# A change to a kernel

A Trainium2 kernel in raw Bass. Each change is traced through the code before it is run; then its result is given, and at the end why.

## The inputs

The reference program's inputs, by name, type and shape:

~~~text
x: float32 [32, 64, 128]
ctx_1024: float32 [32, 64, 128]
mask_BxS2_bf1: bool [32, 64]
L0_xattn_sa_wq: float32 [128, 1024]
L0_xattn_sa_bq: float32 [1024]
L0_xattn_sa_wk: float32 [128, 1024]
L0_xattn_sa_bk: float32 [1024]
L0_xattn_sa_wv: float32 [128, 1024]
L0_xattn_sa_bv: float32 [1024]
L0_xattn_sa_wo: float32 [1024, 128]
L0_xattn_sa_bo: float32 [128]
L0_xattn_ca_wq: float32 [128, 1024]
L0_xattn_ca_bq: float32 [1024]
L0_xattn_ca_wk: float32 [128, 1024]
L0_xattn_ca_bk: float32 [1024]
L0_xattn_ca_wv: float32 [128, 1024]
L0_xattn_ca_bv: float32 [1024]
L0_xattn_ca_wo: float32 [1024, 128]
L0_xattn_ca_bo: float32 [128]
L0_xattn_ffn_w1: float32 [128, 512]
L0_xattn_ffn_b1: float32 [512]
L0_xattn_ffn_w2: float32 [512, 128]
L0_xattn_ffn_b2: float32 [128]
L0_xattn_ln1_g: float32 [128]
L0_xattn_ln1_b: float32 [128]
L0_xattn_ln2_g: float32 [128]
L0_xattn_ln2_b: float32 [128]
L0_xattn_ln3_g: float32 [128]
L0_xattn_ln3_b: float32 [128]
L1_xattn_Wq: float32 [128, 1024]
L1_xattn_Wk: float32 [128, 1024]
L1_xattn_Wv: float32 [128, 1024]
L1_xattn_Wo: float32 [1024, 128]
L1_xattn_ln_gamma: float32 [128]
L1_xattn_ln_beta: float32 [128]
~~~

## The kernel

This version passes the check below. Parts that the changes do not touch are left out, as marked.

~~~python
from contextlib import ExitStack
import numpy as np
import concourse.bass as bass
from concourse import mybir
ALU = mybir.AluOpType
ACT = mybir.ActivationFunctionType
F32 = mybir.dt.float32
F32R = mybir.dt.float32r
BF16 = mybir.dt.bfloat16
AX_X = mybir.AxisListType.X
B, S, E = 32, 64, 128
H, D = 16, 64
PAIRS = H // 2
UNITS = B // 2
CU = 2
CT = CU * 128
LAYERS = 3
N = LAYERS * UNITS
FFN = 512
FC = FFN // 128
HALF = PAIRS // 2
NEG = -1.0e30
BANKS = 4
FIRST, END = -2, N + 2
def projected(u):
    g = u // 2 + 1
    return g if g < N // 2 else None
def ffn_chunk(u):
    g = (u - 5) // 2
    return g if u % 2 and UNITS // 2 <= g < UNITS else None
def attends(u):
    return 0 <= u < N
def turns(u):
    return 0 <= u - 1 < N
def finishes(u):
    return 0 <= u - 2 < N
def rotary(u):
    return projected(u) is not None and projected(u) * 2 // UNITS == 2
def split_heads(u):
    return 2 * UNITS <= u < N
def heads_in_ring(u):
    return finishes(u) and u >= 2 * UNITS
def turned_in(u):
    return projected(u + 1) if u % 2 else projected(u)
def turn_in_step(g):
    return 2 * g - 3 if by_head(2 * g - 2) else 2 * g - 2
def by_head(u):
    return attends(u) and rotary(u)
def fills(u):
    heads = [("O", b, "A") for b in range(2)] if heads_in_ring(u) else []
    turn_in = [("T", 0, "AD")] if u % 2 == 0 and projected(u) is not None and not by_head(u) else []
    values = [("V", j, "A") for j in range(2)] if attends(u) else []
    probabilities = [("P", j, "A") for j in range(2)] if turns(u) else []
    result = [("Y", 0, "D")] if finishes(u) else []
    project = []
    if projected(u) is not None:
        name = "K" if u % 2 else "Q"
        for j in range(4):
            project.append((name + "r", j, "D") if rotary(u) else (name, j, "ADAA"[j]))
    late = u > 0 and u % UNITS == 0
    early, late = ([], values) if late else (values, [])
    next_in = [("T", 0, "AD")] if u % 2 and by_head(u + 1) else []
    if by_head(u):
        ffn = [("FT", 0, "AD")], [("F1", 0, "A"), ("F1", 1, "A")], [("F2", 0, "D")]
        into, inside, outof = ffn if ffn_chunk(u) is not None else ([], [], [])
        return project[:2] + heads + project[2:] + into + values + inside + result + probabilities + outof + next_in
    if ffn_chunk(u) is not None:
        k = len(project) // 2
        return heads + early[:1] + [("FT", 0, "AD")] + early[1:] + probabilities + project[:2] + [("F1", 0, "A")] \
            + project[2:k] + [("F1", 1, "D")] + project[k:] + [("F2", 0, "D")] + result + late + next_in
    if u % 2:
        return heads + early + probabilities + project + result
    k = len(project) // 2
    return heads + turn_in + early + probabilities + project[:k] + result + project[k:] + late
class Tally:
    def __init__(self, events):
        self.events = {u: [tuple(e) for e in events(u)] for u in range(FIRST, END)}
    def before(self, u):
        return sum(len(self.events[v]) for v in range(FIRST, u))
    def at(self, u, *event):
        return self.before(u) + self.events[u].index(event) + 1
FILL = Tally(lambda u: [(n, j) for n, j, _ in fills(u)])
EMPTY_A = Tally(lambda u: [(n, j) for n, j, who in fills(u) if "A" in who])
EMPTY_D = Tally(lambda u: [(n, j) for n, j, who in fills(u) if "D" in who])
ALL_FILLS = [(u, n, j, who) for u in range(FIRST, END) for n, j, who in fills(u)]
SCORED = Tally(lambda u: [()] if attends(u) else [])
SHIFTED = Tally(lambda u: [(0,), (1,)] if attends(u) and not by_head(u) else [])
EXPED = Tally(lambda u: [(0,), (1,)] if attends(u) else [])
NORMED = Tally(lambda u: [(0,), (1,)] if attends(u) else [])
WEIGHTED = Tally(lambda u: [()] if finishes(u) and not heads_in_ring(u) else [])
HEADED = Tally(lambda u: [(0,), (1,)] if finishes(u) and not heads_in_ring(u) else [])
def by_vector(u):
    return u == END - 1
def vector_steps(u):
    softmax = [("sum",), ("recip",)] + ([] if split_heads(u) else [("rinv",)]) if attends(u) else []
    ffn = [("fstat", 0), ("fstat", 1), ("fmv", 0), ("fmv", 1), ("fgain", 0), ("fgain", 1)] if ffn_chunk(u) is not None else []
    ffn_out = [("fout", 0), ("fout", 1)] if ffn_chunk(u - 1) is not None else []
    result = [("stat",), ("mv",)] if finishes(u) else []
    quick = [("gain",), ("out",)] if by_vector(u) else []
    maxima = ([("max", 0)] if split_heads(u) else [("max", 0), ("max", 1)]) if attends(u) else []
    if by_head(u):
        return maxima + ([] if split_heads(u) else [("eighth",)]) + result + ffn + ffn_out + softmax
    return maxima + softmax + ffn + result + ffn_out + quick
VSTEP = Tally(vector_steps)
LN_STEPS = ["eps", "rstd", "mr", "scaled", "norm", "gain"]
def residual_steps(u):
    return [("rbias",), ("rbo",), ("res",)] if finishes(u) and u - 2 < 2 * UNITS else []
PSTEP = Tally(lambda u: residual_steps(u)
              + ([("fres",)] if ffn_chunk(u) is not None else [])
              + ([(n, 0) for n in (LN_STEPS[:2] if by_vector(u) else LN_STEPS + ["out"])] if finishes(u) else [])
              + ([("feps",), ("frstd",)] if ffn_chunk(u) is not None else []))
ROTATED = Tally(lambda u: [(n, j) for n, j, _ in fills(u) if n[1:] == "r"])
def vector_order(u):
    emptied = [("empty", at) for at, (_, _, who) in enumerate(fills(u)) if "D" in who]
    if not attends(u):
        return (emptied[:1] + [("weights", 0), ("weights", 1)] + emptied[1:]) if u < 0 else emptied
    before = [("norm", u - 1, 0), ("norm", u - 1, 1)] if by_head(u - 1) else []
    ffn_out = [("fout", 0)] if ffn_chunk(u - 1) is not None else []
    if by_head(u):
        return [("max", 0)] + ([] if split_heads(u) else [("max", 1)]) + [("weights", 0)] + emptied[:4] + before + emptied[4:] \
            + ffn_out + [("sum", 0)]
    head = [("max", 0)] + ([] if split_heads(u) else [("max", 1)]) + before + [("shift", 0), ("shift", 1), ("weights", 0)]
    n = 1 if u % 2 == 0 and projected(u) is not None or ffn_chunk(u) is not None else 0
    return head + emptied[:n] + [("sum", 0)] + emptied[n:n + 1] + [("norm", u, 0)] + emptied[n + 1:n + 2] \
        + [("norm", u, 1)] + emptied[n + 2:] + ffn_out
def build(nc, a, out):
    ctx = ExitStack()
    with ctx:
        def sb(name, shape, dt=F32):
            return ctx.enter_context(nc.sbuf_tensor(name, shape, dt))
        def psum(name):
            return ctx.enter_context(nc.psum_tensor(name, [128, 512], F32))
        def sem(name):
            return ctx.enter_context(nc.semaphore(name))
        X = sb("X", [128, UNITS, E])
        C = sb("C", [128, UNITS, E])
        xT_hi = sb("xT_hi", [128, 2, CU, 3 * S], F32R)
        xT_lo = sb("xT_lo", [128, 2, CU, 3 * S], F32R)
        cT_hi = sb("cT_hi", [128, UNITS // CU, CU, 3 * S], F32R)
        cT_lo = sb("cT_lo", [128, UNITS // CU, CU, 3 * S], F32R)
        w_raw = [sb(f"w{n}_raw", [128, H * D]) for n in "qkv"]
        w_hi = [sb(f"w{n}_hi", [128, H * D], F32R) for n in "qkv"]
# ... lines 143 to 163 left out
        vv = sb("vv", [128, 2, 2, PAIRS, D])
        probs = sb("probs", [128, 2, H, S])
        probsT = sb("probsT", [128, 2, 512])
        headsT = sb("headsT", [128, PAIRS, 2, S])
# ... lines 168 to 192 left out
        ps_a = ctx.enter_context(nc.psum_tensor("ps_a", [128, 4, 512], F32))
# ... lines 194 to 212 left out
        bvwo_read = sem("bvwo_read")
        filled = sem("filled")
        act_emptied = sem("act_emptied")
        dve_emptied = sem("dve_emptied")
        scored = sem("scored")
        shifted = sem("shifted")
        exped = sem("exped")
        normed = sem("normed")
        weighted = sem("weighted")
        headed = sem("headed")
# ... lines 223 to 229 left out
        def weight(layer, which):
            return a[prefix[layer] + (("w" if layer < 2 else "W") + which)]
        def rows(ap):
            return ap.partition_broadcast(128)
        N_CONST = 2
        EYES, CAUSAL, W1_SPLIT = 4, 7, 9
        READY = 4
        FIRST_MASKED, FIRST_VALID, MASKED, VALID, OTHER_VALID, FOLD = 2, 5, 7, 10, 13, 17
        def parts_ready(layer, n):
            return layer + (2 if n == 0 else 1)
        def new_weights(u, after_input=False):
            if u < 0:
                return {(-2, False): (0, 0), (-2, True): (0, 1), (-1, False): (0, 2)}.get((u, after_input))
            if not after_input and UNITS - 3 <= u <= 2 * UNITS and u % UNITS in (13, 14, 0):
                return (u + 3) // UNITS, {13: 0, 14: 1, 0: 2}[u % UNITS]
            return None
        def inputs_of(g):
            layer, place = g * CU // UNITS, g % (UNITS // CU)
            x = (xT_hi[:, g % 2, :, :], xT_lo[:, g % 2, :, :])
            return x, (cT_hi[:, place, :, :], cT_lo[:, place, :, :]) if layer else x
        def by_unit(columns):
            return columns.rearrange("e (u t) -> e u t", u=CU)
        def turned(j):
            a, b = (turn[:, j % 2, k, :].rearrange("d (h t) -> d h t", h=2) for k in range(2))
            return a, b[:, ::-1, :]
        def ring(u, at):
            return ps_p[(FILL.before(u) + at) % BANKS]
        def head_bank(u, b):
            return ring(u, head_at(u) + b) if heads_in_ring(u) else ps_a[:, 2 + b, :]
        def head_at(u):
            return [n for n, _, _ in fills(u)].index("O")
        @block.sync
        def _(sp):
# ... lines 263 to 282 left out
            sp.dma_start(C[:, :, :], context).then_inc(late_loaded, 16)
            result = out.rearrange("(u b) s e -> (b s) u e", b=2)
            for u in range(1, END + 1):
                if u in (1, UNITS + 1):
# ... lines 287 to 290 left out
                if u == UNITS + 3:
                    sp.wait_ge(filled, FILL.at(UNITS + 1, "Y", 0))
                    sp.dma_start(wo[:, 0, :, :], weight(2, "o").rearrange("(p r) e -> r p e", r=128)).then_inc(wo_loaded, 16)
                done = u - 3
                if 2 * UNITS <= done < N:
# ... lines 296 to 299 left out
                    v = done % 2
                    sp.dma_start(result[:, done % UNITS:done % UNITS + 1, :], y_out[:, v:v + 1, :]).then_inc(stored[v], 16)
            for v in range(2):
                sp.wait_ge(stored[v], 16 * UNITS // 2)
        @block.tensor
        def _(pe):
            mm = nc.tensor.matmul
            def split_product(dst, w, x):
                mm(dst, w[0], x[0], start=True, stop=False)
                mm(dst, w[0], x[1], start=False, stop=False)
                return mm(dst, w[1], x[0], start=False, stop=True)
            def scores(u):
                par, v, layer = u // 2 % 2, u % 2, u // UNITS
                if by_head(u - 1):
                    pe.wait_ge(exped, EXPED.before(u))
                elif SHIFTED.before(u):
                    pe.wait_ge(shifted, SHIFTED.before(u))
                if layer == 2 and v == 0:
                    pe.wait_ge(rotated, ROTATED.before(u))
                elif v == 0:
                    pe.wait_ge(act_emptied, EMPTY_A.at(u - 1, "K", 3))
                    pe.wait_ge(dve_emptied, EMPTY_D.at(u - 1, "K", 1))
                if layer == 2:
                    if u == 2 * UNITS:
                        pe.wait_ge(setup_dve, FOLD)
                        pe.wait_ge(headed, HEADED.before(u))
                    for i in range(4):
                        for b in range(2):
# ... lines 328 to 341 left out
                    return
                for h in range(2):
                    for b in range(2):
                        of = slice(64 * h, 64 * h + 64)
                        m = mask[of, 0 if layer == 0 else 1, u % UNITS, b:b + 1, :]
                        mm(ps_a[64 * b:64 * b + 64, h ^ b, :], eye_bf[of, of], m.broadcast_to([64, 8, S]),
                           start=True, stop=False, skip_group_check=True)
                for p in range(PAIRS):
                    for h in range(2):
                        for b in range(2):
                            t = (2 * v + b) * S
                            of = slice(64 * h, 64 * h + 64)
                            last = mm(ps_a[64 * b:64 * b + 64, h ^ b, 64 * p:64 * p + 64],
                                      qT[of, par, p, t:t + S], kT[of, par, p, t:t + S],
                                      start=False, stop=True, skip_group_check=True)
                last.then_inc(scored, 1)
            def weight_values(u):
                w, last = u - 2, None
                pe.wait_ge(act_emptied, EMPTY_A.at(u - 1, "P", 1))
                if heads_in_ring(u):
                    for b in range(2):
                        bank_free(u, head_at(u) + b)
                for p in range(PAIRS):
                    for g in range(2):
                        for b in range(2):
                            c = g ^ b
                            of = slice(64 * g, 64 * g + 64)
                            q = 128 * (p % HALF) + 64 * b
                            before, last = last, mm(head_bank(u, b)[64 * c:64 * c + 64, 64 * p:64 * p + 64],
                                      vv[of, w % 2, c, p, :], probsT[of, p // HALF, q:q + 64],
                                      start=True, stop=True, skip_group_check=True)
                if heads_in_ring(u):
                    before.then_inc(filled, 1)
                    last.then_inc(filled, 1)
                else:
                    last.then_inc(weighted, 1)
            def bank_free(u, at):
                n = FILL.before(u) + at
                if n >= BANKS:
                    was_u, was_name, was_j, who = ALL_FILLS[n - BANKS]
                    if "A" in who:
                        pe.wait_ge(act_emptied, EMPTY_A.at(was_u, was_name, was_j))
                    if "D" in who:
                        pe.wait_ge(dve_emptied, EMPTY_D.at(was_u, was_name, was_j))
            def fill(u, at, name, j):
                bank = ring(u, at)
                bank_free(u, at)
                if name == "T":
                    g = turned_in(u)
                    layer, first = g * CU // UNITS, g * CU % UNITS
                    if layer == 0:
                        pe.wait_ge([first_x_loaded, second_x_loaded][g] if g < 2 else x_loaded, 16)
                    elif layer == 1:
                        pe.wait_ge(late_loaded, 32)
                        pe.wait_ge(pool_step, PSTEP.at(g * CU + 1 - UNITS + 2, "out", 0))
                    else:
                        pe.wait_ge(dve_step, VSTEP.at(g * CU + 6 - UNITS, "fout", 1))
                    for k in range(CU):
                        last = nc.tensor.transpose(bank[:, 128 * k:128 * k + 128], X[:, first + k, :], eye[:, :])
                    for k in range(CU if layer == 1 else 0):
                        last = nc.tensor.transpose(bank[:, CT + 128 * k:CT + 128 * k + 128], C[:, first + k, :], eye[:, :])
                elif name == "V":
                    if j == 0 and u % UNITS == 0:
                        pe.wait_ge(w_ready[2], parts_ready(u // UNITS, 2))
                    g, layer = u // 2, u // UNITS
                    if layer < 2:
                        pe.wait_ge(repeated, g + 1)
                    x = [s[:, u % 2, S * j:S * j + 2 * S] for s in inputs_of(g)[1]]
                    w = [s[:, :].rearrange("e (p h d) -> e p h d", h=2, d=D)[:, :, j, :] for s in (w_hi[2], w_lo[2])]
                    mm(bank[:, :], x[0], w[0], start=True, stop=False)
                    mm(bank[:, :], x[0], w[1], start=False, stop=False)
                    last = mm(bank[:, :], x[1], w[0], start=False, stop=True)
                elif name == "P":
                    pe.wait_ge(normed, NORMED.at(u - 1, j))
                    for pp in range(HALF):
                        at_head = 2 * (HALF * j + pp)
                        last = nc.tensor.transpose(bank[:, 128 * pp:128 * pp + 128],
                                                   probs[:, (u - 1) % 2, at_head:at_head + 2, :].rearrange("q h k -> q (h k)"),
                                                   eye[:, :])
                elif name[0] in "QK":
                    n_w = "QK".index(name[0])
                    g = projected(u)
                    x = [s[:, :, 0:2 * S] for s in inputs_of(g)[n_w]]
                    if j == 0:
                        pe.wait_ge(act_emptied, EMPTY_A.at(turn_in_step(g), "T", 0))
                        pe.wait_ge(dve_emptied, EMPTY_D.at(turn_in_step(g), "T", 0))
                        if g * CU % UNITS == 0:
                            pe.wait_ge(w_ready[n_w], parts_ready(g * CU // UNITS, n_w) - (1 if name == "Q" and g == 0 else 0))
                    if (name, j, g) == ("Q", 2, 0):
                        pe.wait_ge(w_ready[0], 2)
                    for k in range(2):
                        of = slice(256 * j + k, 256 * j + 256, 2) if name[1:] == "r" else slice(128 * (2 * j + k), 128 * (2 * j + k) + 128)
                        last = split_product(by_unit(bank[:, CT * k:CT * k + CT]),
                                             [s[:, of] for s in (w_hi[n_w], w_lo[n_w])], x)
                elif name == "Y":
                    if heads_in_ring(u):
                        pe.wait_ge(act_emptied, EMPTY_A.at(u, "O", 1))
                    else:
                        pe.wait_ge(headed, HEADED.at(u, 1))
# ... lines 441 to 443 left out
                    for p in range(PAIRS):
                        last = mm(bank[:, 0:E], headsT[:, p, :, :].rearrange("r b q -> r (b q)"), wo[:, layer % 2, p, :],
                                  start=(p == 0), stop=(p == PAIRS - 1))
                elif name == "FT":
                    pe.wait_ge(pool_step, PSTEP.at(u - 2, "out", 0))
                    for v in range(2):
                        k = (u - 5 + v) % 4
                        last = nc.tensor.transpose(bank[:, 128 * v:128 * v + 128], x2[:, k, :], eye[:, :])
                elif name == "F1":
                    if j == 0:
                        pe.wait_ge(setup_pool, W1_SPLIT)
                        pe.wait_ge(act_emptied, EMPTY_A.at(u, "FT", 0))
                        pe.wait_ge(dve_emptied, EMPTY_D.at(u, "FT", 0))
                    for k in range(2):
# ... lines 458 to 461 left out
                else:
                    if by_head(u):
                        pe.wait_ge(act_emptied, EMPTY_A.at(u, "F1", 1))
                    else:
                        pe.wait_ge(act_emptied, EMPTY_A.at(u, "F1", 0))
                        pe.wait_ge(dve_emptied, EMPTY_D.at(u, "F1", 1))
                    for v in range(2):
                        for c in range(FC):
                            last = mm(bank[:, E * v:E * v + E], hT[:, c, 128 * v:128 * v + 128], w2[:, c, :],
                                      start=(c == 0), stop=(c == FC - 1))
                last.then_inc(filled, 1)
            def bias_of_values():
                pe.wait_ge(bv_folded, 2)
                for layer in range(2):
                    last = mm(ps_a[:, 2 + layer, 0:E], ones, turn[:, layer, :, :].rearrange("r h d -> r (h d)")[:, 0:E],
                              start=True, stop=True)
                    last.then_inc(bvwo_done, 1)
            def keep_clock(n):
                for _ in range(n):
                    mm(ps_a[:, 0, 0:128], eye[:, :], eye[:, :], start=True, stop=True)
            pe.wait_ge(setup_pool, EYES)
            keep_clock(2)
            for u in range(FIRST, END):
# ... lines 485 to 488 left out
                if u == 2:
                    pe.wait_ge(bvwo_read, 2)
                if finishes(u) and not heads_in_ring(u):
                    weight_values(u)
                for at, (name, j, _) in enumerate(fills(u)):
                    if (name, j) == ("O", 0):
                        weight_values(u)
                    elif name != "O":
                        fill(u, at, name, j)
                    if u == FIRST and name == "T":
                        keep_clock(4)
                if u == 1:
                    bias_of_values()
        @block.scalar
        def _(act):
            def empty(u, at, name, j):
                bank = ring(u, at)
                act.wait_ge(filled, FILL.before(u) + at + 1)
                if name == "O":
                    ins = nc.scalar.activation(headsT[:, :, j, :], bank[:, :].rearrange("r (p q) -> r p q", q=S), ACT.Copy)
                elif name == "T":
                    g = turned_in(u)
                    for k, (hi, _) in enumerate(inputs_of(g)[:2 if g * CU // UNITS == 1 else 1]):
                        ins = nc.scalar.activation(hi[:, :, 0:2 * S], by_unit(bank[:, CT * k:CT * k + CT]), ACT.Copy)
                elif name == "FT":
                    ins = nc.scalar.activation(x2T_hi[:, :], bank[:, 0:CT], ACT.Copy)
                elif name == "V":
                    ins = nc.scalar.activation(vv[:, u % 2, j, :, :].rearrange("k p d -> k (p d)"), bank[:, :], ACT.Copy)
                elif name == "P":
                    ins = nc.scalar.activation(probsT[:, j, :], bank[:, :], ACT.Copy)
                elif name in ("Q", "K"):
                    g = projected(u)
                    to, bias = (qT, bq) if name == "Q" else (kT, bk)
                    for k in range(2):
                        p = 2 * j + k
                        ins = nc.scalar.activation(to[:, g % 2, p, :], bank[:, CT * k:CT * k + CT], ACT.Identity,
                                                   bias=bias[:, g * CU // UNITS, p:p + 1])
                elif name == "F1":
                    for k in range(2):
                        c = 2 * j + k
                        ins = nc.scalar.activation(hT[:, c, :], bank[:, CT * k:CT * k + CT], ACT.Relu,
                                                   bias=b1[:, c:c + 1])
                ins.then_inc(act_emptied, 1)
            def heads_out(u):
                act.wait_ge(weighted, WEIGHTED.at(u))
                for b in range(2):
                    nc.scalar.activation(headsT[:, :, b, :], head_bank(u, b).rearrange("r (p q) -> r p q", q=S), ACT.Copy)\
                      .then_inc(headed, 1)
            def exponentials(u, j):
                if by_head(u):
                    act.wait_ge(dve_step, VSTEP.at(u, "max", 0) if split_heads(u) else VSTEP.at(u, "eighth"))
                    for n in range(8 * j, 8 * j + 8):
                        if split_heads(u):
                            scale, bank, k = 1.0, n % 4, n // 4
                            at = 4 * bank + k
                        else:
                            scale, bank, k = float(D) ** -0.5, n % 2, n // 2
                            at = PAIRS * bank + k
                        ins = nc.scalar.activation(probs[:, u % 2, n, :], ps_a[:, bank, 64 * k:64 * k + 64], ACT.Exp,
                                                   bias=top[:, at:at + 1], scale=scale)
                    ins.then_inc(exped, 1)
                    return
                act.wait_ge(shifted, SHIFTED.at(u, j))
                if split_heads(u):
                    p = probs[:, u % 2, :, :].rearrange("q (f m) k -> q m f k", m=4)[:, 2 * j:2 * j + 2, :, :]
                    nc.scalar.activation(p, p, ACT.Exp).then_inc(exped, 1)
                    return
                p = probs[:, u % 2, j::2, :]
                nc.scalar.activation(p, p, ACT.Exp, scale=float(D) ** -0.5).then_inc(exped, 1)
            def split_high(u, after_input=False):
                if new_weights(u, after_input) is None:
                    return
                layer, n = new_weights(u, after_input)
                if (layer, n) == (0, 0):
                    act.wait_ge(half_loaded, 16)
                    nc.scalar.activation(w_hi[0][:, 0:H * D // 2], w_raw[0][:, 0:H * D // 2], ACT.Copy).then_inc(w_hi_ready[0], 1)
                    act.wait_ge(w_loaded[0], 16)
                    nc.scalar.activation(w_hi[0][:, H * D // 2:H * D], w_raw[0][:, H * D // 2:H * D], ACT.Copy)\
                      .then_inc(w_hi_ready[0], 1)
                    return
                act.wait_ge(w_loaded[n], 16 * (layer + 1))
                if layer:
                    act.wait_ge(filled, FILL.before(u))
                ins = nc.scalar.activation(w_hi[n][:, :], w_raw[n][:, :], ACT.Copy)
                ins.then_inc(w_hi_ready[n], 1)
            for u in range(FIRST, END):
                if u != FIRST:
                    split_high(u)
                if u == 2:
                    act.wait_ge(const_loaded, 16 * N_CONST)
                if finishes(u) and not heads_in_ring(u):
                    heads_out(u)
                waiting = list(range(2)) if attends(u) else []
                if by_head(u):
                    for at, (name, j, who) in enumerate(fills(u)):
                        if "A" not in who:
                            continue
                        while waiting and ((name, j) == ("V", 0) or (name, j) == ("O", 0) and len(waiting) == 2):
                            exponentials(u, waiting.pop(0))
                        empty(u, at, name, j)
                    continue
                for at, (name, j, who) in enumerate(fills(u)):
                    if "A" not in who:
                        continue
                    if waiting and name not in ("O", "T"):
                        exponentials(u, waiting.pop(0))
                    empty(u, at, name, j)
                    if name == "T":
                        if u == FIRST:
                            split_high(u)
                        split_high(u, after_input=True)
                        if u == -2:
                            act.wait_ge(first_loaded, 16)
                for j in waiting:
                    exponentials(u, j)
        @block.vector
        def _(dve):
            V = nc.vector
            def empty(u, at):
                name, j, _ = fills(u)[at]
                bank = ring(u, at)
                if name[1:] == "r":
                    if j >= 2:
                        dve.wait_ge(rotated, ROTATED.at(u, name, j - 2))
                    elif ROTATED.before(u):
                        dve.wait_ge(rotated, ROTATED.before(u))
                if name in ("T", "FT"):
                    dve.wait_ge(act_emptied, EMPTY_A.at(u, name, j))
                else:
                    dve.wait_ge(filled, FILL.before(u) + at + 1)
                if name == "T":
                    g = turned_in(u)
                    for k, (hi, lo) in enumerate(inputs_of(g)[:2 if g * CU // UNITS == 1 else 1]):
                        ins = V.tensor_tensor(lo[:, :, 0:2 * S], by_unit(bank[:, CT * k:CT * k + CT]),
                                              hi[:, :, 0:2 * S].bitcast(F32), ALU.subtract)
                elif name == "FT":
                    ins = V.tensor_tensor(x2T_lo[:, :], bank[:, 0:CT], x2T_hi[:, :].bitcast(F32), ALU.subtract)
                elif name in ("Q", "K"):
                    g = projected(u)
                    to, bias = (qT, bq) if name == "Q" else (kT, bk)
                    for k in range(2):
                        p = 2 * j + k
                        ins = V.tensor_scalar(to[:, g % 2, p, :], bank[:, CT * k:CT * k + CT],
                                              bias[:, g * CU // UNITS, p:p + 1], None, ALU.add)
                elif name[1:] == "r":
                    ins = V.tensor_tensor(turn[:, j % 2, :, :].rearrange("d a (h b t) -> d a h b t", h=2, t=S),
                                          bank[:, None, :].broadcast_to([128, 2, 512])
                                          .rearrange("d a (h b t) -> d a h b t", h=2, t=S),
                                          rope[:, "QK".index(name[0]), :, None, :].broadcast_to([128, 4, 4, S])
                                          .rearrange("d (a h) b t -> d a h b t", a=2), ALU.mult)
                elif name == "F1":
                    for k in range(2):
                        c = 2 + k
                        ins = V.tensor_scalar(hT[:, c, :], bank[:, CT * k:CT * k + CT], b1[:, c:c + 1], 0.0,
                                              ALU.add, ALU.max)
                elif name == "F2":
                    dve.wait_ge(pool_step, PSTEP.at(u, "fres"))
                    ins = V.tensor_tensor(fz[:, :, :], bank[:, 0:2 * E].rearrange("t (v e) -> t v e", v=2),
                                          fres[:, :, :], ALU.add)
                elif name == "Y":
                    add, unit = res[:, None, :], (u - 2) % UNITS
                    if residual_steps(u):
                        dve.wait_ge(pool_step, PSTEP.at(u, "res"))
                    else:
                        dve.wait_ge(pool_step, PSTEP.at(u - 2, "out", 0))
                        add = X[:, unit:unit + 1, :]
                    ins = V.tensor_tensor(z[:, u % 2:u % 2 + 1, :], bank[:, None, 0:E], add, ALU.add)
                ins.then_inc(dve_emptied, 1)
# ... lines 657 to 667 left out
                if name == "Y":
# ... lines 669 to 672 left out
                    if by_vector(u):
# ... lines 674 to 680 left out
                        V.scalar_tensor_tensor(y_out[:, v, :], z[:, v, :], small[:, 1:2], shift_[:, 3, :],
                                               ALU.mult, ALU.add).then_inc(dve_step, 1)
            def ffn_out(u):
                dve.wait_ge(pool_step, PSTEP.at(u - 1, "frstd"))
                for v in range(2):
                    dve.wait_ge(dve_step, VSTEP.at(u - 1, "fgain", v))
                    V.scalar_tensor_tensor(X[:, (u - 6 + v) % UNITS, :], fz[:, v, :], frstd[:, v:v + 1], shift_[:, 2, :],
                                           ALU.mult, ALU.add).then_inc(dve_step, 1)
            def score_heads(u, j):
                if split_heads(u):
                    return ps_a[:, 2 * j:2 * j + 2, 0:256].rearrange("q m (f k) -> q m f k", k=S)
                return ps_a[:, j, :].rearrange("q (p k) -> q p k", k=S)
            def maximum(u, j):
                dve.wait_ge(scored, SCORED.at(u))
                if split_heads(u):
                    V.tensor_reduce(top[:, :].rearrange("q (m f) -> q m f", m=4),
                                    ps_a[:, :, 0:256].rearrange("q m (f k) -> q m f k", k=S), AX_X, ALU.max,
                                    negate=by_head(u)).then_inc(dve_step, 1)
                else:
                    V.tensor_reduce(top[:, PAIRS * j:PAIRS * j + PAIRS], score_heads(u, j), AX_X, ALU.max)\
                     .then_inc(dve_step, 1)
                    if by_head(u) and j == 1:
                        dve.wait_ge(dve_step, VSTEP.at(u, "max", 1))
                        V.tensor_scalar(top[:, :], top[:, :], -float(D) ** -0.5, None, ALU.mult).then_inc(dve_step, 1)
            def shift(u, j):
                dve.wait_ge(dve_step, VSTEP.at(u, "max", 0 if split_heads(u) else j))
                if split_heads(u):
                    V.tensor_tensor(probs[:, u % 2, :, :].rearrange("q (f m) k -> q m f k", m=4)[:, 2 * j:2 * j + 2, :, :],
                                    score_heads(u, j),
                                    top[:, :].rearrange("q (m f) -> q m f", m=4)[:, 2 * j:2 * j + 2, :, None]
                                    .broadcast_to([128, 2, 4, S]), ALU.subtract).then_inc(shifted, 1)
                else:
                    V.tensor_tensor(probs[:, u % 2, j::2, :], score_heads(u, j),
                                    top[:, PAIRS * j:PAIRS * j + PAIRS, None].broadcast_to([128, PAIRS, S]), ALU.subtract)\
                     .then_inc(shifted, 1)
            def sums(u):
                if u == 0:
                    keys_at_all(0, slice(0, READY), FIRST_MASKED, FIRST_VALID)
                dve.wait_ge(exped, EXPED.at(u, 1))
                V.tensor_reduce(total[:, :], probs[:, u % 2, :, :], AX_X, ALU.add).then_inc(dve_step, 1)
                dve.wait_ge(dve_step, VSTEP.at(u, "sum"))
                V.reciprocal(inv[:, :], total[:, :]).then_inc(dve_step, 1)
                if split_heads(u):
                    return
                dve.wait_ge(dve_step, VSTEP.at(u, "recip"))
                unit = u % UNITS
                V.tensor_scalar(rinv[:, :], inv[:, :], valid[:, u // UNITS, unit:unit + 1], None, ALU.mult)\
                 .then_inc(dve_step, 1)
            def normalise(u, j):
                if j == 0:
                    dve.wait_ge(dve_step, VSTEP.at(u, "recip" if split_heads(u) else "rinv"))
                p = probs[:, u % 2, 8 * j:8 * j + 8, :]
                factor = inv if split_heads(u) else rinv
                V.tensor_tensor(p, p, factor[:, 8 * j:8 * j + 8, None].broadcast_to([128, 8, S]), ALU.mult)\
                 .then_inc(normed, 1)
            def split_rest(u, after_input):
                if new_weights(u, after_input) is None:
                    return
                layer, n = new_weights(u, after_input)
# ... lines 740 to 749 left out
            def masks(units, count):
                V.tensor_scalar(mask[:, 1, units, :, :], mask_u8[:, units, :, :], -NEG, NEG, ALU.mult, ALU.add)\
                 .then_inc(setup_dve, 1)
                dve.wait_ge(setup_dve, count - 1)
                n = units.stop - units.start
                V.tensor_tensor(mask[:, 0, units, :, :].rearrange("q u b k -> q (u b) k"),
                                mask[:, 1, units, :, :].rearrange("q u b k -> q (u b) k"),
                                causal[:, None, :].broadcast_to([128, 2 * n, S]), ALU.min).then_inc(setup_dve, 1)
            def keys_at_all(kind, units, masked, count):
                dve.wait_ge(setup_dve, masked)
                for b in range(2):
                    of = slice(64 * b, 64 * b + 64)
                    V.tensor_reduce(valid[of, kind, units], mask[of, kind, units, b, :], AX_X, ALU.max).then_inc(setup_dve, 1)
                dve.wait_ge(setup_dve, count - 1)
                V.tensor_scalar(valid[:, kind, units], valid[:, kind, units], NEG / 2, None, ALU.is_gt).then_inc(setup_dve, 1)
                dve.wait_ge(setup_dve, count)
            def before_m1():
                dve.wait_ge(mask_loaded, 16)
                dve.wait_ge(setup_pool, CAUSAL)
                masks(slice(0, READY), FIRST_MASKED)
            def before_2():
                dve.wait_ge(const_loaded, 16 * N_CONST)
                masks(slice(READY, UNITS), MASKED)
                for layer in range(2):
                    dve.wait_ge(bvwo_done, layer + 1)
                    V.tensor_copy(bvwo[:, layer, :], ps_a[:, 2 + layer, 0:E]).then_inc(bvwo_read, 1)
            V.memset(valid[:, 2, :], 1.0)
            for u in range(FIRST, END):
# ... lines 778 to 790 left out
                for name, *which, j in vector_order(u):
                    if name == "max":
                        maximum(u, j)
                    elif name == "shift":
                        shift(u, j)
                    elif name == "sum":
                        sums(u)
                    elif name == "norm":
                        normalise(which[0], j)
                    elif name == "fout":
                        ffn_out(u)
                    elif name == "weights":
                        split_rest(u, j == 1)
                        if u == -2 and j == 1:
                            dve.wait_ge(first_loaded, 16)
                    else:
                        empty(u, j)
        @block.gpsimd
        def _(pool):
            G = nc.gpsimd
            def chain(u, *event):
                pool.wait_ge(pool_step, PSTEP.at(u, *event))
            def settled(u, *event):
                if PSTEP.at(u, *event) > 1:
                    pool.wait_ge(pool_step, PSTEP.at(u, *event) - 1)
            def repeat(u):
                pool.wait_ge(act_emptied, EMPTY_A.at(u, "T", 0))
                pool.wait_ge(dve_emptied, EMPTY_D.at(u, "T", 0))
                for part in inputs_of(projected(u))[1]:
                    last = G.tensor_copy(part[:, :, 2 * S:3 * S], part[:, :, 0:S].bitcast(F32))
                last.then_inc(repeated, 1)
            def rotate(u, groups):
                for j in groups:
                    name, to = ("Kr", kT) if u % 2 else ("Qr", qT)
                    pool.wait_ge(dve_emptied, EMPTY_D.at(u, name, j))
                    G.tensor_tensor(to[:, projected(u) % 2, 2 * j:2 * j + 2, :], *turned(j), ALU.add).then_inc(rotated, 1)
            def residual(u):
                layer, unit = (u - 2) // UNITS, (u - 2) % UNITS
                if u > 2:
                    pool.wait_ge(dve_emptied, EMPTY_D.at(u - 1, "Y", 0))
                settled(u, "rbias")
                G.tensor_tensor(zn[:, :], bvwo[:, layer, :], valid[:, layer, unit:unit + 1].broadcast_to([128, E]), ALU.mult)\
                 .then_inc(pool_step, 1)
                chain(u, "rbias")
                G.tensor_tensor(zn[:, :], zn[:, :], bo[:, layer, :], ALU.add).then_inc(pool_step, 1)
                chain(u, "rbo")
                G.tensor_tensor(res[:, :], zn[:, :], X[:, unit, :], ALU.add).then_inc(pool_step, 1)
            def layer_norm(u, src, stats, dst, n, eps):
                tt = G.tensor_tensor
# ... lines 840 to 882 left out
            def before_1():
                pool.wait_ge(first_loaded, 16)
                pool.wait_ge(wo_loaded, 32)
                for layer in range(2):
                    stage = turn[:, layer, :, :].rearrange("r h d -> r (h d)")
                    G.tensor_tensor(stage.rearrange("r (p d) -> r p d", p=PAIRS), wo[:, layer, :, :],
                                    bv[:, layer, :, None].broadcast_to([128, PAIRS, E]), ALU.mult).then_inc(bv_step, 1)
                    for k in range(3):
                        pool.wait_ge(bv_step, 3 * layer + k + 1)
                        half = 512 >> k
                        G.tensor_tensor(stage[:, 0:half], stage[:, 0:half], stage[:, half:2 * half], ALU.add)\
                         .then_inc(bv_step if k < 2 else bv_folded, 1)
            def before_2():
                pool.wait_ge(w1_loaded, 16)
                G.tensor_copy(w1_hi[:, :], w1_raw).then_inc(setup_pool, 1)
                pool.wait_ge(setup_pool, W1_SPLIT - 1)
                G.tensor_tensor(w1_lo[:, :], w1_raw, w1_hi[:, :].bitcast(F32), ALU.subtract).then_inc(setup_pool, 1)
                pool.wait_ge(const_loaded, 16 * N_CONST)
                pool.wait_ge(x_loaded, 16)
                pool.wait_ge(second_x_loaded, 16)
                pool.wait_ge(first_x_loaded, 16)
                pool.wait_ge(bvwo_read, 2)
# ... lines 905 to 927 left out
_INS = ['x', 'ctx_1024', 'mask_BxS2_bf1',
# ... lines 929 to 934 left out
def rotary_tables():
    inv_freq = (1.0 / 10000.0 ** (np.arange(0, D, 2, dtype=np.float32) / np.float32(D))).astype(np.float32)
    angle = np.arange(S, dtype=np.float32)[None, :] * np.tile(inv_freq, 4)[:, None]
    cos, sin = np.cos(angle).astype(np.float32), np.sin(angle).astype(np.float32)
    keys = np.stack([cos, cos, sin, -sin], axis=1)
    return np.ascontiguousarray(np.stack([keys * np.float32(D ** -0.5), keys], axis=1))
def kernel(**inputs):
# ... lines 942 to 954 left out
    aps = {name: nc.dram_tensor("in_" + name, v.shape, mybir.dt.from_np(v.dtype), kind="ExternalInput").ap()
           for name, v in arrays.items()}
    out = nc.dram_tensor("out_0", (B, S, E), F32, kind="ExternalOutput").ap()
# ... lines 958 to 961 left out
~~~

## The check

Each version is built for the chip and then run in the instruction-level simulator with its race detector on. The run must end, and the outputs must be finite and agree with the reference within bounds. A version can fail by a data race, a semaphore race, a deadlock, NaN or inf, wrong values, a read of memory that it has not written, or a refusal by the build. The simulator fills memory that was never written with NaN and refuses most reads of bytes that still belong to an earlier tile. The race detector takes semaphore waits and drains, with what follows from them, as order. Queue order serves between TensorE's matmuls and transposes, except in the row-tile case below; on another engine it does not order a compute instruction's write after an earlier compute instruction's read, whatever the distance. It also counts as data races, when nothing orders them, two engines on one PSUM bank and 32-partition quadrant, reads included; two matmuls from different row tiles of one tiling mode into one bank and quadrant; and two Pool instructions in which different Q7 cores both read or both write the same 16 partitions, the cores being counted from each operand's start partition. A wait on an engine's compute instruction covers its earlier compute instructions. Most reads of SBUF or PSUM bytes last written under another tensor's name are refused, padding included.

## Change 1, to the kernel above

~~~diff
--- before.py
+++ after.py
@@ -46,11 +46,14 @@
     return 2 * g - 3 if by_head(2 * g - 2) else 2 * g - 2
 def by_head(u):
     return attends(u) and rotary(u)
+def defers(u):
+    return by_head(u) and u > 2 * UNITS - 1
 def fills(u):
     heads = [("O", b, "A") for b in range(2)] if heads_in_ring(u) else []
     turn_in = [("T", 0, "AD")] if u % 2 == 0 and projected(u) is not None and not by_head(u) else []
     values = [("V", j, "A") for j in range(2)] if attends(u) else []
-    probabilities = [("P", j, "A") for j in range(2)] if turns(u) else []
+    probabilities = [("P", j, "A") for j in range(2)] if turns(u) and not defers(u) else []
+    deferred = [("PP", j, "A") for j in range(2)] if defers(u - 1) else []
     result = [("Y", 0, "D")] if finishes(u) else []
     project = []
     if projected(u) is not None:
@@ -63,7 +66,7 @@
     if by_head(u):
         ffn = [("FT", 0, "AD")], [("F1", 0, "A"), ("F1", 1, "A")], [("F2", 0, "D")]
         into, inside, outof = ffn if ffn_chunk(u) is not None else ([], [], [])
-        return project[:2] + heads + project[2:] + into + values + inside + result + probabilities + outof + next_in
+        return deferred + into + project[:2] + heads + project[2:] + values + inside + result + probabilities + outof + next_in
     if ffn_chunk(u) is not None:
         k = len(project) // 2
         return heads + early[:1] + [("FT", 0, "AD")] + early[1:] + probabilities + project[:2] + [("F1", 0, "A")] \
@@ -71,7 +74,7 @@
     if u % 2:
         return heads + early + probabilities + project + result
     k = len(project) // 2
-    return heads + turn_in + early + probabilities + project[:k] + result + project[k:] + late
+    return deferred + heads + turn_in + early + probabilities + project[:k] + result + project[k:] + late
 class Tally:
     def __init__(self, events):
         self.events = {u: [tuple(e) for e in events(u)] for u in range(FIRST, END)}
@@ -117,11 +120,13 @@
     before = [("norm", u - 1, 0), ("norm", u - 1, 1)] if by_head(u - 1) else []
     ffn_out = [("fout", 0)] if ffn_chunk(u - 1) is not None else []
     if by_head(u):
-        return [("max", 0)] + ([] if split_heads(u) else [("max", 1)]) + [("weights", 0)] + emptied[:4] + before + emptied[4:] \
-            + ffn_out + [("sum", 0)]
-    head = [("max", 0)] + ([] if split_heads(u) else [("max", 1)]) + before + [("shift", 0), ("shift", 1), ("weights", 0)]
+        n = 4 if ffn_chunk(u) is None else 5
+        turn_in = [e for e in emptied if fills(u)[e[1]][0] == "T"]
+        return [("max", 0)] + ([] if split_heads(u) else [("max", 1)]) + emptied[:n] + before \
+            + [e for e in emptied[n:] if e not in turn_in] + ffn_out + [("sum", 0), ("weights", 0)] + turn_in
+    head = [("max", 0)] + ([] if split_heads(u) else [("max", 1)]) + before + [("shift", 0), ("shift", 1)]
     n = 1 if u % 2 == 0 and projected(u) is not None or ffn_chunk(u) is not None else 0
-    return head + emptied[:n] + [("sum", 0)] + emptied[n:n + 1] + [("norm", u, 0)] + emptied[n + 1:n + 2] \
+    return head + emptied[:n] + [("sum", 0)] + emptied[n:n + 1] + [("weights", 0), ("norm", u, 0)] + emptied[n + 1:n + 2] \
         + [("norm", u, 1)] + emptied[n + 2:] + ffn_out
 def build(nc, a, out):
     ctx = ExitStack()
@@ -357,7 +362,10 @@
                 last.then_inc(scored, 1)
             def weight_values(u):
                 w, last = u - 2, None
-                pe.wait_ge(act_emptied, EMPTY_A.at(u - 1, "P", 1))
+                if defers(u - 1):
+                    pe.wait_ge(act_emptied, EMPTY_A.at(u, "PP", 1))
+                else:
+                    pe.wait_ge(act_emptied, EMPTY_A.at(u - 1, "P", 1))
                 if heads_in_ring(u):
                     for b in range(2):
                         bank_free(u, head_at(u) + b)
@@ -411,12 +419,13 @@
                     mm(bank[:, :], x[0], w[0], start=True, stop=False)
                     mm(bank[:, :], x[0], w[1], start=False, stop=False)
                     last = mm(bank[:, :], x[1], w[0], start=False, stop=True)
-                elif name == "P":
-                    pe.wait_ge(normed, NORMED.at(u - 1, j))
+                elif name in ("P", "PP"):
+                    unit = u - len(name)
+                    pe.wait_ge(normed, NORMED.at(unit, j))
                     for pp in range(HALF):
                         at_head = 2 * (HALF * j + pp)
                         last = nc.tensor.transpose(bank[:, 128 * pp:128 * pp + 128],
-                                                   probs[:, (u - 1) % 2, at_head:at_head + 2, :].rearrange("q h k -> q (h k)"),
+                                                   probs[:, unit % 2, at_head:at_head + 2, :].rearrange("q h k -> q (h k)"),
                                                    eye[:, :])
                 elif name[0] in "QK":
                     n_w = "QK".index(name[0])
@@ -514,7 +523,7 @@
                     ins = nc.scalar.activation(x2T_hi[:, :], bank[:, 0:CT], ACT.Copy)
                 elif name == "V":
                     ins = nc.scalar.activation(vv[:, u % 2, j, :, :].rearrange("k p d -> k (p d)"), bank[:, :], ACT.Copy)
-                elif name == "P":
+                elif name in ("P", "PP"):
                     ins = nc.scalar.activation(probsT[:, j, :], bank[:, :], ACT.Copy)
                 elif name in ("Q", "K"):
                     g = projected(u)
@@ -535,6 +544,8 @@
                     nc.scalar.activation(headsT[:, :, b, :], head_bank(u, b).rearrange("r (p q) -> r p q", q=S), ACT.Copy)\
                       .then_inc(headed, 1)
             def exponentials(u, j):
+                if j == 0 and defers(u - 1):
+                    act.wait_ge(filled, FILL.at(u, "PP", 1))
                 if by_head(u):
                     act.wait_ge(dve_step, VSTEP.at(u, "max", 0) if split_heads(u) else VSTEP.at(u, "eighth"))
                     for n in range(8 * j, 8 * j + 8):
@@ -590,7 +601,7 @@
                 for at, (name, j, who) in enumerate(fills(u)):
                     if "A" not in who:
                         continue
-                    if waiting and name not in ("O", "T"):
+                    if waiting and name not in ("O", "T", "PP"):
                         exponentials(u, waiting.pop(0))
                     empty(u, at, name, j)
                     if name == "T":
~~~

### Trace

1. The hunks, in the diff's order.
 - `defers(u)`: new predicate. With UNITS=16 and N=48, `projected(u)=u//2+1` gives `rotary` for u=30..45, so `by_head` holds for 30..45 and `defers` for 32..45.
 - `fills`: "P" dropped in deferring steps; "PP" put at the front of the next step; "FT" (`into`) moved to the front in by-head steps. Ring `ps_p` slots and the FILL/EMPTY counts are touched.
 - The last `return` of `fills` also gets `deferred`.
 - `vector_order`: "weights" moved later; `emptied[:4]` becomes `emptied[:n]`; "T" put last.
 - `weight_values`: wait names "PP" when deferred.
 - `fill`: "PP" transposes `probs[:, (u-2) % 2]`.
 - ScalarE `empty`: "PP" into `probsT`.
 - `exponentials`: a wait on `filled` for PP 1.
 - ScalarE loop: "PP" excluded from triggering an exponential.

2. Pairing of P and PP. `deferred` exists for u=33..46. Unit 30's P is filled at u=31, since `defers(31)` is false. Unit 31 goes at u=33 as PP, unit 44 at u=46 as PP, and unit 45 at u=46 as P. Each unit is transposed once. `weight_values(33)` uses w=31 and waits for `EMPTY_A.at(33,"PP",1)`; `weight_values(32)` uses `EMPTY_A.at(31,"P",1)`; `weight_values(47)` uses P at 46. All of these events exist, so no `index` call fails here.

3. Could `probsT` be overwritten early? At u=46 the order is PP0, PP1, O0, O1, ..., P0, P1. ScalarE writes `probsT` for P after `filled` for P, whose transpose follows the value matmuls on TensorE, so this closes. The next PP likewise comes after the previous step's O matmuls.

4. Could ScalarE write `probs` before PP has read it? At u=33 `exponentials(33,0)` writes `probs[:,1]`, which PP reads for unit 31. The added `act.wait_ge(filled, FILL.at(u, "PP", 1))` orders it. The ScalarE loop at 33 empties PP0, PP1, FT and then runs the exponential at O0, so that wait can be met.

5. The same question for VectorE. Unit 46 is not `by_head`, so `shift(46, j)` writes `probs[:,0]`, the buffer PP reads at u=46 for unit 44. `shift` waits only for `VSTEP.at(46,"max",0)`, and `maximum` waits for `scored`. The printed TensorE loop leaves only lines before the fills for the call of `scores(46)`, so `scored` for 46 precedes PP at 46 on TensorE. Norms of unit 45 stand between and wait on VectorE's own steps. No printed wait orders PP's read before the shift's write. This is a possible data race at u=46, if the run gets that far.

6. The moved "weights" item. `new_weights(u)` without `after_input` acts at u=13, 14, 16, 29, 30 and 32. Consumers wait on `w_ready`.
 - u=16: `vector_order` gives T, sum, Q1, weights, norms with Y between. V is `late` there, at the end of `fills(16)`, and T, Q1 and Y stand ahead of it. Only T and Q1 precede weights on VectorE, so V's wait can be met.
 - u=13, 14, 29: weights follow `emptied[n]`. The new Q and K parts are first needed in the following step (14, 15, 30), so these close.
 - u=30: `new_weights(30)` is (2, 1), the K weights, first used by Kr at 31. VectorE at 30 empties Qr0..3 and Y, sums, then splits. Nothing in TensorE's step 30 needs the new K part.

7. u=32 is left. `new_weights(32)`: 32 % 16 = 0, so it gives layer (32+3)//16 = 2 and n = 2, the V weights. On TensorE, `fill` for V has `if j == 0 and u % UNITS == 0: pe.wait_ge(w_ready[2], parts_ready(u // UNITS, 2))`, and `parts_ready(2, 2)` is 3. One part per layer is expected: u=-1, u=16 and u=32.
 Is V late here too? The by-head return uses `values` itself, not `early` or `late`. With `ffn_chunk(32)` None, `deferred` empty (`defers(31)` false), P dropped and no `next_in`, `fills(32)` is Qr0, Qr1, O0, O1, Qr2, Qr3, V0, V1, Y. V comes before Y.

8. VectorE at u=32. `emptied` is Qr0, Qr1, Qr2, Qr3, Y, with n=4 since `ffn_chunk(32)` is None. The new order is max, Qr0..Qr3, norm 31 (two), Y, fout (`ffn_chunk(31)` is 13), sum, then weights. The old order had weights straight after max.
 `empty` for Y takes the branch `dve.wait_ge(filled, FILL.before(u) + at + 1)` with at=8, so it needs all nine fills of step 32. TensorE issues Y after V0, and V0 waits for `w_ready[2]` at 3.
 The cycle is VectorE (Y) waits on TensorE (Y after V0), and TensorE (V0) waits on VectorE's `split_rest`, queued behind Y.

9. Can anything else raise `w_ready[2]` to 3? The body of `split_rest` is partly left out. Its call from the "weights" item on VectorE is the printed producer's place, and ScalarE's `split_high` raises `w_hi_ready`, a different semaphore. The V weights of layer 2 get their turn only at u=32, so an earlier third increment would also announce weights not yet split. The unshown lines would have to increment from another engine, which the `dve` routine's placement argues against.
 Can queue order help? VectorE waits in its own order; the Trainium skill's ScalarE/VectorE queues are strict FIFO (PSUM page), so weights cannot pass the blocked Y. TensorE's pull-ahead of weight loads does not pass a semaphore wait in its stream to issue Y's matmul.

10. Remaining places. Early FT at 31, 33 and 35 waits for `PSTEP.at(u-2,"out",0)`, from a step already finished with, and VectorE empties it first (n=5), matching `EMPTY_D` order. "T" is last in `fills`, so moving it last on VectorE keeps the counts. `EMPTY_D` order therefore agrees everywhere traced.

11. Weighing. The u=46 race is real on the printed waits but lies after u=32. The cycle at u=32 does not depend on timing: VectorE blocks on Y, TensorE blocks on V0, and ScalarE then blocks on V0's `filled`. The forecast is a deadlock at u=32. The residual doubt is the left-out part of `split_rest`.

Verdict before the run: it deadlocks (chance of passing: 3 in 100).

### Result

The version deadlocked.

~~~text
DeadlockException: Deadlock detected!
simulate(): machine quiescent with 22 timeline(s) still parked — deadlock:
  core 0 I-10020: parked on SemWait { wait: SyncWait { sync_type: semaphore, id: 125, ant_name: Some("filled"), wait_mode: sem_ge_imm, wait_value: Some(343), wait_reg: None }, receive_overhead_ns: 11 }
  core 0 I-11322: parked on SemWait { wait: SyncWait { sync_type: semaphore, id: 134, ant_name: Some("dve_step"), wait_mode: sem_ge_imm, wait_value: Some(271), wait_reg: None }, receive_overhead_ns: 8 }
  core 0 I-4808: parked on SemWait { wait: SyncWait { sync_type: semaphore, id: 118, ant_name: Some("wv_ready"), wait_mode: sem_ge_imm, wait_value: Some(3), wait_reg: None }, receive_overhead_ns: 29 }
  core 0 I-83: parked on SemWait { wait: SyncWait { sync_type: semaphore, id: 135, ant_name: Some("pool_step"), wait_mode: sem_ge_imm, wait_value: Some(348), wait_reg: None }, receive_overhead_ns: 0 }
  core 0 I-8417: parked on SemWait { wait: SyncWait { sync_type: semaphore, id: 125, ant_name: Some("filled"), wait_mode: sem_ge_imm, wait_value: Some(341), wait_reg: None }, receive_overhead_ns: 8 }
[cut]
~~~

## Trying a fix

Steps 7 and 8 found it: `wv_ready` 3 parks TensorE's V0 at 32; `filled` 341 and 343 match V0 for ScalarE and Y for VectorE. Weights must precede Y. Step 5's race at 46 needs `shift` to await PP 1. The message is cut.

~~~diff
--- before.py
+++ after.py
@@ -123,6 +123,6 @@
         n = 4 if ffn_chunk(u) is None else 5
         turn_in = [e for e in emptied if fills(u)[e[1]][0] == "T"]
-        return [("max", 0)] + ([] if split_heads(u) else [("max", 1)]) + emptied[:n] + before \
-            + [e for e in emptied[n:] if e not in turn_in] + ffn_out + [("sum", 0), ("weights", 0)] + turn_in
+        return [("max", 0)] + ([] if split_heads(u) else [("max", 1)]) + emptied[:n] + [("weights", 0)] + before \
+            + [e for e in emptied[n:] if e not in turn_in] + ffn_out + [("sum", 0)] + turn_in
     head = [("max", 0)] + ([] if split_heads(u) else [("max", 1)]) + before + [("shift", 0), ("shift", 1)]
     n = 1 if u % 2 == 0 and projected(u) is not None or ffn_chunk(u) is not None else 0
@@ -715,4 +715,6 @@
                         V.tensor_scalar(top[:, :], top[:, :], -float(D) ** -0.5, None, ALU.mult).then_inc(dve_step, 1)
             def shift(u, j):
+                if j == 0 and defers(u - 1):
+                    dve.wait_ge(filled, FILL.at(u, "PP", 1))
                 dve.wait_ge(dve_step, VSTEP.at(u, "max", 0 if split_heads(u) else j))
                 if split_heads(u):
~~~

After Qr3, VectorE splits the V weights without needing V0 or Y, so the cycle opens. At 46, PP 0 and PP 1 need norms of unit 44 from step 45 and banks emptied in step 45, so the new wait in `shift` can be met and orders the reads of `probs` before its write. No count changes. The risk left is in the lines left out, chiefly waits in `split_rest` and Pool's order. Chance of passing: 85 in 100.

The patched version passed the check.

The run confirms that the two hunks together remove the deadlock and leave no failure in the check; the patched version was not run on a chip. The first cures the cycle. It gives up the late split at u=30, where it was harmless; moving weights for u=32 alone would keep it. The wait in `shift` closes the race that step 5 read from the code, but no run tested either hunk alone.

## Why change 1 failed

The deciding rule is that an engine passes its own waits in order, so a split queued behind a blocked wait cannot release the engine that must end that wait. It comes from the code's waits and the Trainium skill's PSUM page, which calls the VectorE queue strict FIFO. At u=32 weights stood straight after the maximum before the change, ahead of every bank that VectorE empties; the change put them behind Y, which TensorE issues only after V0. A chip would be expected to hang too: the debugging page lists unsatisfiable semaphore waits as a cause of hangs (not run there).

The trace in hindsight. Steps 7 and 8 decided it. Step 6 says "acts at u=13, 14, 16, 29, 30 and 32"; `new_weights` also acts at -2 and -1, where this change leaves the order alone. Step 9 argued around the unseen `split_rest`; the wait for `wv_ready` 3, still parked in the message, settles that doubt. Step 10's "from a step already finished with" rests on left-out Pool lines. Step 5's race at u=46 assumes the left-out call of `scores`; it is likely real, but no run showed it, since the failing run stops at 32 and the patched version already holds the wait in `shift`.

To carry over. When an item that produces a semaphore is moved later in one engine's order, check for every step where it acts that no wait now ahead of it depends, directly or through other engines, on work that comes only after a wait for that item's increment.
